# A change to a kernel

A Trainium2 kernel in Tile. Each change is traced through the code before it is run; then its result is given, and at the end why.

## The inputs

From the reference program:

~~~python
kernel_name = 'mk_adj_preln_d2_adj_64_eb52b3'
_drawn_inputs = setup_inputs
def setup_inputs(seed: int = 0):
    np.random.seed(seed)
    _w = jnp.asarray
    def _rec_inputs():
        import jax
        import jax.numpy as jnp
        _gk = jax.random.key(seed)
        x = -0.006082 + 1.001 * jax.random.normal(jax.random.fold_in(_gk, 1), (128, 128, 64), jnp.float32)
        _a = jax.random.bernoulli(jax.random.fold_in(_gk, 2), 0.0625, (128, 128, 128))
        _a = jnp.logical_or(_a, jnp.swapaxes(_a, -1, -2))
        _a = jnp.logical_or(_a, jnp.eye(128, dtype=bool))
        _af = _a.astype(jnp.float32)
        _af = _af * jax.random.uniform(jax.random.fold_in(_gk, 3), (128, 128, 128), jnp.float32, 0.05, 4.42607)
        adj = _af
        return x, adj
    x, adj = _rec_inputs()
    def _L0_gnn_setup():
        import jax, jax.numpy as jnp
        import numpy as np
        key = jax.random.key(seed)
        ks = jax.random.split(key, 6)
        B, N, F, H, O = (2, 512, 64, 192, 64)
        x = jax.random.normal(ks[0], (B, N, F), dtype=jnp.float32)
        adj = jax.random.normal(ks[1], (B, N, N), dtype=jnp.float32)
        W1 = jax.random.normal(ks[2], (2 * F, H), dtype=jnp.float32) * (1.0 / np.sqrt(2 * F))
        b1 = jax.random.normal(ks[3], (H,), dtype=jnp.float32) * 0.02
        W2 = jax.random.normal(ks[4], (H, O), dtype=jnp.float32) * (1.0 / np.sqrt(H))
        b2 = jax.random.normal(ks[5], (O,), dtype=jnp.float32) * 0.02
        return {'x': x, 'adj': adj, 'W1': W1, 'b1': b1, 'W2': W2, 'b2': b2}
    _L0_gnn_all = _L0_gnn_setup()
    _L0_gnn_in = {k: v for k, v in _L0_gnn_all.items() if k in ('W1', 'b1', 'W2', 'b2', )}
    del _L0_gnn_all
    def _L1_gnn_setup():
        import jax, jax.numpy as jnp
        import numpy as np
        B, N, F_IN, F_OUT = (32, 2048, 64, 64)
        key = jax.random.key(seed)
        k1, k2, k3 = jax.random.split(key, 3)
        vertices = jax.random.normal(k1, (B, N, F_IN), dtype=jnp.float32)
        g_mat = jax.random.uniform(k2, (B, N, N), dtype=jnp.float32)
        W = jax.random.normal(k3, (F_OUT, F_IN), dtype=jnp.float32) * (1.0 / np.sqrt(F_IN))
        return {'vertices': vertices, 'g_mat': g_mat, 'W': W}
    _L1_gnn_all = _L1_gnn_setup()
    _L1_gnn_in = {k: v for k, v in _L1_gnn_all.items() if k in ('W', )}
    del _L1_gnn_all
    return {
        "x": x,
        "adj": adj,
        "L0_gnn_W1": _L0_gnn_in["W1"],
        "L0_gnn_b1": _L0_gnn_in["b1"],
        "L0_gnn_W2": _L0_gnn_in["W2"],
        "L0_gnn_b2": _L0_gnn_in["b2"],
        "L1_gnn_W": _L1_gnn_in["W"],
    }
def setup_inputs(seed=0):
    import zlib
    import numpy as np
    out = dict(_drawn_inputs(seed))
    spreads = {}
    factors = {}
    for name, (base, spread) in spreads.items():
        noise = np.random.default_rng([zlib.crc32(name.encode()), seed]).standard_normal(out[name].shape)
        drawn = base * np.exp(spread * noise) if base else spread * noise
        out[name] = jnp.asarray(drawn.astype(out[name].dtype))
    for name, factor in factors.items():
        out[name] = (out[name] * factor).astype(out[name].dtype)
    return out
~~~

## The kernel

This version passes the check below. Parts that the changes do not touch are left out, as marked.

~~~python
from contextlib import ExitStack
import concourse.bass as bass
import concourse.tile as tile
from concourse import mybir
from concourse.masks import make_identity
from concourse._compat import with_exitstack
F32 = mybir.dt.float32
BF16 = mybir.dt.bfloat16
I32 = mybir.dt.int32
AF = mybir.ActivationFunctionType
ALU = mybir.AluOpType
AX = mybir.AxisListType
PSUM = bass.MemoryType.PSUM
BIG = 128.0
def dense_path(tc, x, adj, W1, b1, W2, b2, W, out):
    nc = tc.nc
    B, N, F = x.shape
    H = W1.shape[1]
    O = W2.shape[1]
    P = 128
    HC = H // 2
    NJ = 4
    EPS = 1e-5
    with ExitStack() as ctx:
        const = ctx.enter_context(tc.tile_pool(name="dconst", bufs=1))
        work = ctx.enter_context(tc.tile_pool(name="dwork", bufs=2))
        ps = ctx.enter_context(tc.tile_pool(name="dps", bufs=2, space=PSUM))
        ident = const.tile([P, P], F32, tag="dident", name="dident")
        make_identity(nc, ident)
        eps = const.tile([P, 1], F32, tag="deps", name="deps")
        nc.gpsimd.memset(eps, EPS)
        wa = const.tile([F, H], F32, tag="dwa", name="dwa")
        wb = const.tile([F, H], F32, tag="dwb", name="dwb")
        w2 = const.tile([HC, 2, O], F32, tag="dw2", name="dw2")
        b1c = const.tile([HC, 2], F32, tag="db1", name="db1")
        b2s = const.tile([P, O], F32, tag="db2", name="db2")
        wl = const.tile([O, F], F32, tag="dwl", name="dwl")
        wlt = const.tile([F, O], F32, tag="dwlt", name="dwlt")
# ... lines 39 to 44 left out
        pw = ps.tile([F, O], F32, tag="dsm", name="dpw")
        nc.tensor.transpose(pw, wl, ident[0:O, 0:O])
        nc.vector.tensor_copy(wlt, pw)
        def norm(src, tag):
            sm = work.tile([P, 1], F32, tag="dsmm", name=f"dsm{tag}")
            nc.vector.tensor_reduce(sm, src, AX.X, ALU.add)
            mean = work.tile([P, 1], F32, tag="dmean", name=f"dmean{tag}")
            nc.vector.tensor_scalar(mean, sm, 1.0 / F, None, ALU.mult)
            xc = work.tile([P, F], F32, tag="dxc", name=f"dxc{tag}")
            nc.vector.tensor_scalar(xc, src, mean, None, ALU.subtract)
            sq = work.tile([P, F], F32, tag="dsq", name=f"dsq{tag}")
            nc.vector.tensor_tensor(sq, xc, xc, ALU.mult)
            vs = work.tile([P, 1], F32, tag="dvs", name=f"dvs{tag}")
            nc.vector.tensor_reduce(vs, sq, AX.X, ALU.add)
            sd = work.tile([P, 1], F32, tag="dsd", name=f"dsd{tag}")
            nc.scalar.activation(sd, vs, AF.Sqrt, bias=eps, scale=1.0 / F)
            rs = work.tile([P, 1], F32, tag="drs", name=f"drs{tag}")
            nc.vector.reciprocal(rs, sd)
            h = work.tile([P, F], F32, tag=f"dh{tag}", name=f"dh{tag}")
            nc.vector.tensor_scalar(h, xc, rs, 0.0, ALU.mult, ALU.max)
            return h
        with tc.For_i(0, B, 1) as b:
            xt = work.tile([P, F], F32, tag="dx", name="dx")
            nc.sync.dma_start(xt, x[bass.ds(b, 1)].rearrange("b n f -> n (b f)"))
            at = work.tile([P, N], F32, tag="dadj", name="dadj")
            nc.sync.dma_start(at, adj[bass.ds(b, 1)].rearrange("b j k -> j (b k)"))
            mask = work.tile([P, N], F32, tag="dmask", name="dmask")
            nc.vector.tensor_scalar(mask, at, 0.0, None, ALU.is_gt)
            h = norm(xt, "a")
            pt = ps.tile([P, P], F32, tag="dsm", name="dpt")
            nc.tensor.transpose(pt[0:F, :], h, ident)
            hT = work.tile([F, N], F32, tag="dhT", name="dhT")
            nc.vector.tensor_copy(hT, pt[0:F, :])
            pt2 = ps.tile([P, P], F32, tag="dsm", name="dpt2")
            nc.tensor.transpose(pt2, at, ident)
            aT = work.tile([P, N], F32, tag="daT", name="daT")
            nc.vector.tensor_copy(aT, pt2)
            mT = work.tile([P, N], F32, tag="dmT", name="dmT")
            nc.vector.tensor_scalar(mT, aT, 0.0, None, ALU.is_gt)
            Aq, Cq, hm = [], [], []
            for c in range(2):
                hs = slice(c * HC, (c + 1) * HC)
                pa = ps.tile([P, P], F32, tag="dsm", name=f"dpa{c}")
                nc.tensor.matmul(pa[0:HC, :], wa[:, hs], hT, start=True, stop=False)
                nc.tensor.matmul(pa[0:HC, :], wb[:, hs], hT, start=False, stop=True)
                a = work.tile([HC, N], F32, tag=f"dA{c}", name=f"dA{c}")
                nc.vector.tensor_scalar(a, pa[0:HC, :], b1c[:, c : c + 1], None, ALU.add)
                pc = ps.tile([P, P], F32, tag="dsm", name=f"dpc{c}")
                nc.tensor.matmul(pc[0:HC, :], wb[:, hs], hT, start=True, stop=True)
                cc = work.tile([HC, N], F32, tag=f"dC{c}", name=f"dC{c}")
# ... lines 95 to 97 left out
                hm.append(work.tile([HC, N], F32, tag=f"dhm{c}", name=f"dhm{c}"))
            for jb in range(N // NJ):
                mk = ps.tile([HC, NJ, N], F32, tag="dmk", name=f"dmk{jb}")
# ... lines 101 to 110 left out
                for c in range(2):
                    t = work.tile([HC, NJ, N], F32, tag="dt", name=f"dt{jb}_{c}")
# ... lines 113 to 123 left out
            py = ps.tile([P, O], F32, tag="dy", name="dpy")
# ... lines 125 to 127 left out
            x1 = work.tile([P, F], F32, tag="dx1", name="dx1")
            nc.vector.tensor_tensor(x1, py, xt, ALU.add)
            h2 = norm(x1, "b")
            pg = ps.tile([P, P], F32, tag="dsm", name="dpg")
            nc.tensor.matmul(pg[0:F, :], h2, aT, start=True, stop=True)
            ag = work.tile([F, N], F32, tag="dag", name="dag")
            nc.vector.tensor_copy(ag, pg[0:F, :])
            po = ps.tile([P, O], F32, tag="dy", name="dpo")
            nc.tensor.matmul(po, ag, wlt, start=True, stop=True)
            ot = work.tile([P, O], F32, tag="dot", name="dot")
# ... lines 138 to 151 left out
):
    nc = tc.nc
    def mm(*args, **kw):
        return tc.keep_in_program_order(nc.tensor.matmul(*args, **kw))
    def tp(*args, **kw):
        return tc.keep_in_program_order(nc.tensor.transpose(*args, **kw))
    class Engine:
        held, planned = True, False
        def __init__(self, engine):
            self.engine = engine
        def __getattr__(self, name):
            f = getattr(self.engine, name)
            def call(*args, **kw):
                ins = f(*args, **kw)
                return tc.keep_in_program_order(ins) if Engine.held else ins
            return call
    vec, act, pool, sp = (Engine(e) for e in (nc.vector, nc.scalar, nc.gpsimd, nc.sync))
    B, N, F = x.shape
    H = W1.shape[1]
    O = W2.shape[1]
    P = 128
    G = 4
    NG = B // G
    D = 6
    E = 128
    Q = 4
    QN = N // Q
    JH = 64
    ND = D * JH
    C0 = 128
    C1 = H - C0
    K3 = 3 * QN
    EPS = 1e-5
    assert N == P and F == 64 and O == F and C1 == 64 and B == NG * G
    flag = ctx.enter_context(tc.tile_pool(name="flag", bufs=1))
    ovf = flag.tile([P, G], F32, tag="ovf", name="ovf")
    vec.memset(ovf, 0.0)
    ovi = flag.tile([1, 1], I32, tag="ovi", name="ovi")
    with ExitStack() as main:
        const = main.enter_context(tc.tile_pool(name="const", bufs=1))
        loads = main.enter_context(tc.tile_pool(name="loads", bufs=2))
        grp = main.enter_context(tc.tile_pool(name="grp", bufs=2))
        one = main.enter_context(tc.tile_pool(name="one", bufs=1))
        tmp = main.enter_context(tc.tile_pool(name="tmp", bufs=2))
        ps_g = main.enter_context(tc.tile_pool(name="ps_g", bufs=1, space=PSUM))
        ps_m = main.enter_context(tc.tile_pool(name="ps_m", bufs=1, space=PSUM))
        turns = {"g": 0, "m": 0}
        def buffer(kind, key, n):
            if Engine.planned:
                return BANKS[key]
            turns[kind] += 1
            return turns[kind] % n
        def gtile(name, key=None):
            i = buffer("g", key, 3)
            return ps_g.tile([P, 2, 512], F32, tag=f"g{i}", name=name)
        def mtile(name, key=None):
            i = buffer("m", key, 2)
            return ps_m.tile([P, 512], F32, tag=f"m{i}", name=name)
        eps = const.tile([P, 1], F32, tag="eps", name="eps")
        pool.memset(eps, EPS)
        first = const.tile([P, 1], F32, tag="first", name="first")
        act.activation(first, eps, AF.Sqrt)
        w2bd = const.tile([P, 2, O], F32, tag="w2bd", name="w2bd")
        wl1 = const.tile([P, P], F32, tag="wl1", name="wl1")
        ident = const.tile([P, P], F32, tag="ident", name="ident")
        make_identity(nc, ident)
        ones = const.tile([P, P], F32, tag="ones", name="ones")
        pool.memset(ones, 1.0)
        oneb = const.tile([P, P], BF16, tag="oneb", name="oneb")
        vec.memset(oneb, 1.0)
        negb = const.tile([P, 1], BF16, tag="negb", name="negb")
        vec.memset(negb, -1.0)
        id64 = const.tile([P, 4], F32, tag="id64", name="id64")
        vec.tensor_tensor(id64, ident[:, 0:4], ident[:, F : F + 4], ALU.add)
        upper = const.tile([P, P], F32, tag="upper", name="upper")
        pool.affine_select(
            upper, ones, pattern=[[1, P]], base=0, channel_multiplier=-1,
            compare_op=ALU.is_gt, fill=0.0,
        )
        trib = const.tile([P, P], BF16, tag="trib", name="trib")
        vec.scalar_tensor_tensor(trib, ident, BIG, upper, ALU.mult, ALU.add)
        triq = const.tile([P, P], BF16, tag="triq", name="triq")
        vec.memset(triq, 0.0)
# ... lines 235 to 237 left out
        triq3 = tmp.tile([P, Q, 3, QN], BF16, tag="u0", name="triq3", bufs=1)
        for part in range(3):
            vec.tensor_copy(
                triq3[:, :, part], triq.rearrange("p (q j) -> p q j", q=Q)
            )
        pool.memset(w2bd, 0.0)
        pool.memset(wl1, 0.0)
        iov = const.tile([P, E], F32, tag="iov", name="iov")
        pool.iota(
            iov, pattern=[[1, E]], base=0, channel_multiplier=0,
            allow_small_or_imprecise_dtypes=True,
        )
        identb = const.tile([P, P], BF16, tag="identb", name="identb")
        id32 = const.tile([P, QN], F32, tag="id32", name="id32")
        id3 = const.tile([P, QN], BF16, tag="id3", name="id3")
        upb = const.tile([P, P], BF16, tag="upb", name="upb")
        ioe = const.tile([P, E], F32, tag="ioe", name="ioe")
        def constants():
            vec.tensor_scalar(ioe, iov, BIG, None, ALU.add)
            vec.tensor_reduce(
                id32, ident.rearrange("p (q j) -> p j q", q=Q), AX.X, ALU.add
            )
            vec.tensor_copy(id3, id32)
        def constants2():
            vec.tensor_copy(identb, ident)
            vec.tensor_copy(upb, upper)
        w1 = const.tile([P, 2, H], F32, tag="w1", name="w1")
        w2a = const.tile([C0, O], F32, tag="w2a", name="w2a")
        w2h = const.tile([C0, O], F32, tag="w2h", name="w2h")
        wl1t = const.tile([P, P], F32, tag="wl1t", name="wl1t")
        b2s = const.tile([P, O], F32, tag="b2s", name="b2s")
        b1c = const.tile([P, 1], F32, tag="b1c", name="b1c")
        bias = const.tile([P, H + O], F32, tag="bias", name="bias")
        wp = const.tile([P, 2 * H + O], F32, tag="wp", name="wp")
        wab = wp[:, H : 2 * H]
        biasp = const.tile([P, H + O], BF16, tag="biasp", name="biasp")
        def weight_loads():
            act.dma_start(w2a, W2[0:C0, :])
            act.dma_start(b1c, b1[0:C0].unsqueeze(1))
            act.dma_start(bias[:, 0:H], b1.unsqueeze(0).to_broadcast([P, H]))
            act.dma_start(b2s, b2.unsqueeze(0).to_broadcast([P, O]))
            for p in range(2):
                s = slice(p * F, (p + 1) * F)
                sp.dma_start(w1[s], W1.rearrange("(t f) h -> f t h", t=2))
        def weight_loads2():
            for p in range(2):
                s = slice(p * F, (p + 1) * F)
                sp.dma_start(w2bd[s, p, :], W2[C0:H, :])
                sp.dma_start(wl1[s, s], W)
        b1x = tmp.tile([P, P], F32, tag="qj", name="b1x", bufs=1)
        wT = one.tile([P, P], F32, tag="wT", name="wT")
        def weights_a():
            vec.tensor_scalar(w2h, w2a, 0.5, None, ALU.mult)
            vec.tensor_copy(b1x, b1c.to_broadcast([P, P]))
        def weights_b():
            pbw = gtile("pbw")
            mm(pbw[:, 0, 0:O], b1x, w2h, start=True, stop=True)
            vec.tensor_tensor(wab, w1[:, 0], w1[:, 1], ALU.add)
            tp(pbw[:, 1, 0:P], wab[:, 0:C0], ident)
            vec.tensor_scalar(wp[:, 0:H], w1[:, 1], -1.0, None, ALU.mult)
            vec.tensor_copy(wT, pbw[:, 1, 0:P])
            return pbw
        def weights_b2(pbw):
            pc = mtile("pc")
            mm(pc[:, 0:O], wT, w2h, start=True, stop=True)
            vec.tensor_copy(wp[:, 2 * H : 2 * H + O], pc[:, 0:O])
            vec.tensor_tensor(bias[:, H : H + O], pbw[:, 0, 0:O], b2s, ALU.add)
        left = [bias]
        def weights_c(i):
            pt = one.tile([P, H + O], BF16, tag=f"bp{i}", name=f"bp{i}")
            vec.tensor_copy(pt, left[i])
            if i == 0:
                vec.tensor_scalar(biasp, pt, id64[:, i : i + 1], None, ALU.mult)
            else:
                vec.scalar_tensor_tensor(
                    biasp, pt, id64[:, i : i + 1], biasp, ALU.mult, ALU.add
                )
            if i < 2:
                left.append(one.tile([P, H + O], F32, tag=f"br{i}", name=f"br{i}"))
                vec.tensor_tensor(left[i + 1], left[i], pt, ALU.subtract)
        def weights_d(g):
            pl = mtile("pl")
            tp(pl[:, 0:P], wl1, ident)
            vec.tensor_copy(wl1t, pl[:, 0:P])
        groups: dict[int, dict] = {}
        def bc(t, n, axis):
            shape = list(t.shape)
            shape.insert(axis, n)
            return t.unsqueeze(axis).to_broadcast(shape)
        def norm_a(src, u):
            st = tmp.tile([P, G, 6], F32, tag="st", name=f"st{u}")
            mv = tmp.tile([P, G, 2], F32, tag="mv", name=f"mv{u}")
            for b in range(G):
                vec.bn_stats(st[:, b, :], src[:, b, :])
            for b in range(G):
                vec.bn_aggr(mv[:, b, :], st[:, b, :])
            return mv
        def norm_s(mv, u):
            sd = tmp.tile([P, G], F32, tag="sd", name=f"sd{u}")
            sq = act.activation(sd, mv[:, :, 1], AF.Sqrt, bias=eps)
            if u == "a1":
                tc.keep_in_program_order(sq)
            rs = tmp.tile([P, G], F32, tag="rs", name=f"rs{u}")
            vec.reciprocal(rs, sd)
            mr = tmp.tile([P, G], F32, tag="mr", name=f"mr{u}")
            vec.scalar_tensor_tensor(mr, mv[:, :, 0], -1.0, rs, ALU.mult, ALU.mult)
            return rs, mr
        def norm_b(src, mv, to, u, scales=None):
            rs, mr = scales or norm_s(mv, u)
            for b in range(G):
                act.activation(
                    to(b), src[:, b, :], AF.Relu, bias=mr[:, b : b + 1], scale=rs[:, b : b + 1]
                )
        def root(mv, u):
            sd = tmp.tile([P, G], F32, tag="sd", name=f"sd{u}")
            act.activation(sd, mv[:, :, 1], AF.Sqrt, bias=eps)
            return sd
        def scale(mv, sd, u):
            rs = tmp.tile([P, G], F32, tag="rs", name=f"rs{u}")
            vec.reciprocal(rs, sd)
            mr = tmp.tile([P, G], F32, tag="mr", name=f"mr{u}")
            vec.scalar_tensor_tensor(mr, mv[:, :, 0], -1.0, rs, ALU.mult, ALU.mult)
            return rs, mr
        def normed(to, src, scales, b):
            rs, mr = scales
            act.activation(to, src[:, b, :], AF.Relu, bias=mr[:, b : b + 1], scale=rs[:, b : b + 1])
        def stats_a(g):
            d = groups[g]
            d["mv"] = norm_a(d["x"], f"a{g}")
        def root_a(g):
            groups[g]["sd"] = root(groups[g]["mv"], f"a{g}")
        def scale_a(g):
            d = groups[g]
            d["scales"] = scale(d["mv"], d["sd"], f"a{g}")
            d["h"] = tmp.tile([P, 2, 2, F], F32, tag="h", name=f"h{g}", bufs=1)
        def norm1(g, b):
            d = groups[g]
            normed(d["h"][:, b % 2, b // 2, :], d["x"], d["scales"], b)
        def root_b(g):
            groups[g]["sd"] = root(groups[g]["mv"], f"b{g}")
        def scale_b(g):
            d = groups[g]
            d["scales"] = scale(d["mv"], d["sd"], f"b{g}")
            d["h2"] = tmp.tile([P, G, F], F32, tag="h2", name=f"h2{g}", bufs=1)
        def norm2(g, b):
            d = groups[g]
            normed(d["h2"][:, b, :], d["x1"], d["scales"], b)
        def load(g):
            d = groups[g] = {}
            d["x"] = loads.tile([P, G, F], F32, tag="x", name=f"x{g}", bufs=3)
            sp.dma_start(d["x"], x[g * G : (g + 1) * G].rearrange("b n f -> n b f"))
            d["adj"] = loads.tile([P, G, N], F32, tag="adj", name=f"adj{g}")
            sp.dma_start(d["adj"], adj[g * G : (g + 1) * G].rearrange("b j k -> j b k"))
        def keep_busy(tile, n):
            for _ in range(n):
                mm(tile, oneb, bc(oneb, 4, 1), start=True, stop=True, skip_group_check=True)
        def adj_pe(g):
            d = groups[g]
            pt = d["pt"] = mtile(f"pt{g}", "adj_pe")
            for b in range(G):
                tp(pt[:, b * N : (b + 1) * N], d["adj"][:, b, :], ident)
        def adj_act(g):
            d = groups[g]
            d["adjT"] = grp.tile([P, G, N], F32, tag="adjT", name=f"adjT{g}", bufs=4)
            act.activation(
                d["adjT"].rearrange("k b j -> k (b j)"), d["pt"], AF.Copy
            )
        def mask(g):
            d = groups[g]
            d["maskT"] = grp.tile([P, G, N], BF16, tag="maskT", name=f"maskT{g}", bufs=4)
            vec.tensor_scalar(d["maskT"], d["adjT"], 0.0, -1.0, ALU.is_gt, ALU.mult)
        def pre_norm(g):
            d = groups[g]
            d["h"] = tmp.tile([P, 2, 2, F], F32, tag="h", name=f"h{g}", bufs=1)
            norm_b(d["x"], d["mv"], lambda b: d["h"][:, b % 2, b // 2, :], f"a{g}", d.get("scales"))
        def rank_pe(g):
            d = groups[g]
            d["pq"] = mtile(f"pq{g}", "rank_pe")
            mm(
                d["pq"], triq, d["maskT"].rearrange("k b j -> k (b j)"), start=True, stop=True
            )
        def rank_act(g):
            d = groups[g]
            d["qs"] = grp.tile([P, G, N], BF16, tag="qs", name=f"qs{g}")
            qf = d["qs"].rearrange("k b j -> k (b j)")
            act.activation(qf, d["pq"], AF.Copy)
        def over(g):
            d = groups[g]
            d["ov"] = grp.tile([P, G, N], BF16, tag="ov", name=f"ov{g}")
            vec.tensor_scalar(d["ov"], d["qs"], float(D) + BIG, None, ALU.is_ge)
        def slot(g, i):
            d = groups[g]
            if i == 0:
                d["S"] = one.tile([P, D, G * N], BF16, tag="S", name=f"S{g}")
            vec.tensor_scalar(
                d["S"][:, i], d["qs"].rearrange("k b j -> k (b j)"),
                float(i) + BIG, None, ALU.is_equal,
            )
        def slots_dma(g):
            d = groups[g]
            d["S3"] = grp.tile([K3, Q, D, G * N], BF16, tag="S3", name=f"S3{g}")
            for q in range(Q):
                for part in range(3):
                    sp.dma_start(
                        d["S3"][part * QN : (part + 1) * QN, q],
                        d["S"][q * QN : (q + 1) * QN],
                    )
        def first_ranks(g, qp):
            d = groups[g]
            pk = gtile(f"pk{g}_{qp}")
            if qp == 0:
                d["q3"] = tmp.tile([K3, Q, G * N], BF16, tag="T", name=f"q3{g}", bufs=3)
            for i in range(2):
                q = 2 * qp + i
                mm(
                    pk[0:K3, i], triq3[:, q].rearrange("k t j -> k (t j)"),
                    d["maskT"].rearrange("k b j -> k (b j)"), start=True, stop=True,
                )
            act.activation(d["q3"][:, 2 * qp : 2 * qp + 2], pk[0:K3], AF.Copy)
        def first_slots(g, q):
            d = groups[g]
            if "S3" not in d:
                d["S3"] = grp.tile([K3, Q, D, G * N], BF16, tag="S3", name=f"S3{g}")
            for i in range(D):
                vec.tensor_scalar(
                    d["S3"][:, q, i], d["q3"][:, q], float(i) + BIG, None, ALU.is_equal
                )
        def hT_pe(g):
            d = groups[g]
            ph = d["ph"] = mtile(f"ph{g}", "hT_pe")
            for r in range(2):
                tp(
                    ph[:, r * N : (r + 1) * N],
                    d["h"][:, r].rearrange("n p f -> n (p f)"),
                    ident,
                )
        def hT_act(g):
            d = groups[g]
            d["hT"] = tmp.tile([P, 2, N], F32, tag="hT", name=f"hT{g}", bufs=1)
            act.activation(
                d["hT"].rearrange("p r n -> p (r n)"), d["ph"][:, 0 : 2 * N], AF.Copy
            )
        def count_pe(g):
            d = groups[g]
            pd = d["pd"] = mtile(f"pd{g}", "count_pe")
            for b in range(G):
                mm(
                    pd[:, b : b + 1], d["maskT"][:, b, :], negb, start=True, stop=True
                )
                mm(
                    pd[:, G + b : G + b + 1], d["ov"][:, b, :], oneb[:, 0:1], start=True, stop=True
                )
        def count_dve(g):
            d = groups[g]
            pd = d["pd"]
            d["dn"] = grp.tile([P, 2, G], F32, tag="dn", name=f"dn{g}")
            vec.tensor_copy(d["dn"].rearrange("j t b -> j (t b)"), pd[:, 0 : 2 * G])
            d["ns"] = grp.tile([P, G], F32, tag="ns", name=f"ns{g}")
            vec.scalar_tensor_tensor(
                d["ns"], pd[:, G : 2 * G], float(Q * D), d["dn"][:, 0], ALU.add, ALU.subtract
            )
            d["half"] = tmp.tile([P, G], F32, tag="half", name=f"half{g}")
            vec.tensor_scalar(
                d["half"], pd[:, G : 2 * G], -0.5, 0.5, ALU.mult, ALU.add
            )
            d["nb"] = tmp.tile([P, G], BF16, tag="nb", name=f"nb{g}")
            vec.tensor_copy(d["nb"], pd[:, G : 2 * G])
        def pp_pe(g, r, between=None):
            d = groups[g]
            if r == 0:
                d["ca"] = grp.tile([P, 3, 2, G, H], BF16, tag="ca", name=f"ca{g}")
                d["z"] = grp.tile([P, G, C0], F32, tag="z", name=f"z{g}")
                d["z1"] = grp.tile([P, 2, 2, C1], F32, tag="z1", name=f"z1{g}")
                d["e"] = grp.tile([P, G, O], F32, tag="e", name=f"e{g}", bufs=3)
            pp = d["pp", r] = gtile(f"pp{g}_{r}", f"pp_pe|{r}")
            for p in range(2):
                s = slice(p * F, (p + 1) * F)
                mm(
                    pp[:, p, 0 : 2 * H + O], d["hT"][s, r], wp[s, :],
                    start=True, stop=False, skip_group_check=True,
                )
            if between:
                between()
            for p in range(2):
                s = slice(p * F, (p + 1) * F)
                mm(
                    pp[:, p, H : 2 * H + O], oneb[s, :], biasp[s, :],
                    start=False, stop=True, skip_group_check=True,
                )
        def part(g, r, i):
            return groups[g]["ca"][:, i].rearrange("n t (p r) u -> n r p t u", p=2)[:, r]
        def both(g, r):
            return groups[g]["pp", r][:, :, 0 : 2 * H].rearrange("n p (t u) -> n p t u", t=2)
        def pp_ca(g, r):
            act.activation(part(g, r, 0), both(g, r), AF.Copy)
        def pp_z(g, r):
            d = groups[g]
            for p in range(2):
                b = 2 * p + r
                for to, us, f in (
                    (d["z"][:, b], slice(0, C0), AF.Abs),
                    (d["z1"][:, r, p], slice(C0, H), AF.Relu),
                ):
                    act.activation(to, both(g, r)[:, p, 1, us], f, scale=d["ns"][:, b : b + 1])
        def pp_e(g, r):
            d = groups[g]
            for p in range(2):
                b = 2 * p + r
                vec.scalar_tensor_tensor(
                    d["e"][:, b], d["pp", r][:, p, 2 * H : 2 * H + O], d["dn"][:, 0, b : b + 1],
                    d["x"][:, b], ALU.mult, ALU.add,
                )
        def pp_rest(g, r):
            d = groups[g]
            d["rest", r] = tmp.tile([P, 2, 2, H], F32, tag="rest", name=f"rest{g}_{r}")
            vec.tensor_tensor(d["rest", r], both(g, r), part(g, r, 0), ALU.subtract)
        def pp_second(g, r):
            act.activation(part(g, r, 1), groups[g]["rest", r], AF.Copy)
        def pp_third(g, r, engines=(pool, pool)):
            rest = groups[g]["rest", r]
            for t, engine in enumerate(engines):
                engine.tensor_tensor(
                    part(g, r, 2)[:, :, t], rest[:, :, t], part(g, r, 1)[:, :, t], ALU.subtract
                )
        def pre_proj(g, r, between=None):
            pp_pe(g, r, between)
            pp_ca(g, r)
            return (
                lambda: pp_rest(g, r), lambda: pp_z(g, r), lambda: pp_e(g, r),
                lambda: pp_second(g, r), lambda *engines: pp_third(g, r, engines),
            )
        def own_pe(g):
            d = groups[g]
            pa = d["pa"] = mtile(f"pa{g}", "own_pe")
            for n, (b, jhs) in enumerate(OWN):
                o = slice(n * N + jhs[0] * JH, n * N + jhs[-1] * JH + JH)
                for i in range(3):
                    mm(
                        pa[:, o], d["ca"][:, i, 1, b, 0:C0],
                        identb[:, jhs[0] * JH : jhs[-1] * JH + JH], start=i == 0, stop=i == 2,
                    )
        def own_dve(g):
            d = groups[g]
            d["at"] = grp.tile([P, len(OWN), N], F32, tag="at", name=f"at{g}")
            for n, (b, jhs) in enumerate(OWN):
                o = slice(jhs[0] * JH, jhs[-1] * JH + JH)
                vec.tensor_copy(d["at"][:, n, o], d["pa"][:, n * N + o.start : n * N + o.stop])
        def stack(g):
            d = groups[g]
            d["k3"] = grp.tile([K3, Q, 2, G, H], BF16, tag="k3", name=f"k3{g}")
            order = [(part, q) for part in range(3) for q in range(Q)]
            if g == 0:
                order = [(part, q) for qp in range(2) for part in range(3) for q in (2 * qp, 2 * qp + 1)]
            for part, q in order:
                sp.dma_start(
                    d["k3"][part * QN : (part + 1) * QN, q],
                    d["ca"][q * QN : (q + 1) * QN, part],
                )
        def edge_pe(g):
            d = groups[g]
            pv = d["pv"] = mtile(f"pv{g}", "edge_pe")
            mm(pv[:, 0:G], upb, d["nb"], start=True, stop=True)
            mm(pv[:, G : 2 * G], oneb, d["nb"], start=True, stop=True)
        def edge_dve(g):
            d = groups[g]
            pv = d["pv"]
            vec.tensor_tensor(ovf, ovf, pv[:, G : 2 * G], ALU.max)
            mid = tmp.tile([P, G], F32, tag="mid", name=f"mid{g}")
            vec.tensor_tensor(mid, d["half"], pv[:, 0:G], ALU.subtract)
            d["mid"] = mid
        def edge_abs(g, b):
            d = groups[g]
            if b == 0:
                d["et"] = tmp.tile([P, G, E], F32, tag="et", name=f"et{g}", bufs=1)
            act.activation(d["et"][:, b, :], iov, AF.Abs, bias=d["mid"][:, b : b + 1])
        def place_pe(g):
            d = groups[g]
            pj = d["pj"] = mtile(f"pj{g}", "place_pe")
            for b in range(G):
                mm(
                    pj[:, b * N : (b + 1) * N], d["ov"][:, b, :], trib,
                    start=b == 0, stop=False, skip_group_check=True,
                )
            mm(
                pj.rearrange("j (b k) -> j b k", b=G), upb, bc(d["nb"], N, 2),
                start=False, stop=True, skip_group_check=True,
            )
        def place_act(g):
            d = groups[g]
            d["qj"] = tmp.tile([P, G, N], BF16, tag="qj", name=f"qj{g}", bufs=1)
            act.activation(d["qj"].rearrange("j b k -> j (b k)"), d["pj"], AF.Copy)
        def edge_relu(g, b):
            d = groups[g]
            act.activation(
                d["et"][:, b, :], d["et"][:, b, :], AF.Relu, bias=d["half"][:, b : b + 1]
            )
        def edge_rows(g):
            d = groups[g]
            d["R"] = grp.tile([P, G, E], BF16, tag="R", name=f"R{g}")
            act.activation(d["R"], d["et"], AF.Relu, bias=ones[:, 0:1], scale=-1.0)
        def turn_pe(g):
            d = groups[g]
            pr = d["prt"] = mtile(f"prt{g}", "turn_pe")
            for b in range(G):
                mm(
                    pr[:, b * N : (b + 1) * N], d["R"][:, b, :], identb, start=True, stop=True
                )
        def turn_act(g):
            d = groups[g]
            d["RT"] = grp.tile([P, G, N], F32, tag="RT", name=f"RT{g}")
            act.activation(d["RT"].rearrange("e b j -> e (b j)"), d["prt"], AF.Copy, scale=-1.0)
        def find_pe(g):
            d = groups[g]
            pg = d["pgq"] = mtile(f"pgq{g}", "find_pe")
            for b in range(G):
                mm(
                    pg[:, b * E : (b + 1) * E], d["qj"][:, b, :], d["R"][:, b, :],
                    start=True, stop=True,
                )
        def find_dve(g):
            d = groups[g]
            d["S2"] = grp.tile([P, G, E], BF16, tag="S2", name=f"S2{g}")
            vec.tensor_tensor(
                d["S2"], d["pgq"].rearrange("k (b e) -> k b e", b=G), bc(ioe, G, 1), ALU.is_equal
            )
        def x_pe(g, r):
            d = groups[g]
            px = d["px", r] = mtile(f"px{g}_{r}", f"x_pe|{r}")
            for p in range(2):
                b = 2 * p + r
                for t, one_hot in enumerate(("S2", "R")):
                    for i in range(3):
                        mm(
                            px[:, p * H : (p + 1) * H], d[one_hot][:, b, :], d["ca"][:, i, t, b],
                            start=t + i == 0, stop=t + i == 3,
                        )
        def x_act(g, r):
            d = groups[g]
            if r == 0:
                d["X"] = grp.tile([P, G, H], F32, tag="X", name=f"X{g}", bufs=1)
            px = d["px", r]
            pxv = px[:, 0 : 2 * H].rearrange("e (p u) -> e p u", p=2)
            act.activation(d["X"][:, r::2, 0:C0], pxv[:, :, 0:C0], AF.Abs)
            act.activation(d["X"][:, r::2, C0:H], pxv[:, :, C0:H], AF.Relu)
        def slot_sum(g):
            d = groups[g]
            d["hs"] = tmp.tile([P, G, N], F32, tag="hs", name=f"hs{g}", bufs=1)
            for p in range(2):
                bs = slice(2 * p, 2 * p + 2)
                pool.tensor_tensor(
                    d["hs"][:, bs], d["hm0"][:, 0, bs], d["hm0"][:, 1, bs], ALU.add
                )
# ... lines 690 to 703 left out
        def sum0_dve(g):
            d = groups[g]
            ph = d["pe0"]
            d["u0"] = tmp.tile([P, G, N], F32, tag="u0", name=f"u0{g}", bufs=1)
            vec.tensor_tensor(
                d["u0"], d["hs"], ph.rearrange("h (b j) -> h b j", b=G), ALU.subtract
            )
# ... lines 711 to 724 left out
        def sum1_dve(g):
            d = groups[g]
            ph = d["pe1"]
            d["u1"] = tmp.tile([P, 2, N], F32, tag="u1", name=f"u1{g}", bufs=1)
            vec.tensor_tensor(
                d["u1"], d["hm1"], ph[:, 0 : 2 * N].rearrange("h (r j) -> h r j", r=2), ALU.subtract
            )
        def y_pe(g):
            d = groups[g]
            py = d["py"] = mtile(f"py{g}", "y_pe")
# ... lines 735 to 744 left out
        def x1_dve(g):
            d = groups[g]
            d["x1"] = grp.tile([P, G, F], F32, tag="x1", name=f"x1{g}")
            vec.tensor_tensor(
                d["x1"], d["py"][:, 0 : G * O].rearrange("j (b o) -> j b o", b=G), d["e"], ALU.add
            )
        def stats_b(g):
            d = groups[g]
            d["mv"] = norm_a(d["x1"], f"b{g}")
        def agg_pe(g):
            d = groups[g]
            pg = d["pga"] = mtile(f"pga{g}", "agg_pe")
            for b in (0, 2, 1, 3):
                p, r = b // 2, b % 2
                mm(
                    pg[p * F : (p + 1) * F, r * N : (r + 1) * N], d["h2"][:, b], d["adjT"][:, b],
                    start=True, stop=True,
                )
        def agg_act(g):
            d = groups[g]
            d["agg"] = tmp.tile([P, 2, N], F32, tag="agg", name=f"agg{g}", bufs=1)
            act.activation(
                d["agg"].rearrange("p r n -> p (r n)"), d["pga"][:, 0 : 2 * N], AF.Copy
            )
        def out_pe(g):
            d = groups[g]
            po = d["po"] = mtile(f"po{g}", "out_pe")
            por = po[:, 0 : G * O].rearrange("j (p r o) -> j r p o", p=2, r=2)
            for r in range(2):
                mm(por[:, r], d["agg"][:, r], wl1t, start=True, stop=True)
        def out_dve(g):
            d = groups.pop(g)
            po = d["po"]
            ot = tmp.tile([P, G, O], F32, tag="ot", name=f"ot{g}", bufs=1)
            vec.tensor_tensor(
                ot, po[:, 0 : G * O].rearrange("j (b o) -> j b o", b=G), d["x1"], ALU.add
            )
            sp.dma_start(out[g * G : (g + 1) * G].rearrange("b n o -> n b o"), ot)
        class Job:
            def __init__(self, g, t, kind, b, jh, qp):
                self.g, self.kind, self.b, self.jh, self.qp = g, kind, b, jh, qp
                self.gt = gtile(f"g{g}_{kind}_{b}_{jh}_{qp}", t)
                self.seeded = False
                if kind == 0:
                    self.parts = [(b, slice(0, C0), slice(0, P))]
                else:
                    self.parts = [
                        (2 * p + b, slice(C0, H), slice(p * C1, (p + 1) * C1)) for p in range(2)
                    ]
            def cols(self, rows, i):
                return self.gt[rows, i, 0:ND].rearrange("h (d j) -> h d j", d=D)
            def seed(self):
                self.seeded = True
                n = [b for b, _ in OWN].index(self.b)
                own = groups[self.g]["at"][:, n, self.jh * JH : (self.jh + 1) * JH]
                act.activation(
                    self.gt[:, :, 0:ND].rearrange("h i (d j) -> h i d j", d=D),
                    bc(bc(own, D, 1), 2, 1), AF.Copy,
                )
# ... lines 804 to 824 left out
            def drain(self):
# ... lines 826 to 828 left out
                if self.kind == 0:
                    if "hm0" not in d:
                        d["hm0"] = grp.tile([P, 2, G, N], F32, tag="hm0", name=f"hm0{g}")
# ... lines 832 to 838 left out
                if key not in d:
                    d[key] = tmp.tile([P, 2, 2 * D, JH], F32, tag="T", name=f"{key}_{g}", bufs=3)
# ... lines 841 to 850 left out
                if d[key + "n"] == 2:
                    if "hm1" not in d:
                        d["hm1"] = grp.tile([P, 2, N], F32, tag="hm1", name=f"hm1{g}")
# ... lines 854 to 857 left out
        OWN = ((0, (0, 1)), (2, (0,)))
        PLAN = {
# ... lines 860 to 883 left out
        PLAN0 = {
# ... lines 885 to 905 left out
            15: "pp_second|1|1 edge_rows|1 adj_pe|2",
            16: "pp_third|1|1 own_pe|1 own_dve|1",
            17: "adj_act|2 norm1|2|2",
            19: "stack|1 find_pe|1",
            20: "norm1|2|0",
            21: "mask|2",
            22: "find_dve|1 turn_pe|1",
            23: "seed|1 turn_act|1 rank_pe|2",
        }
        BANKS = {
            0: 1, 1: 0, 2: 1, 3: 2, 4: 1, 5: 0, 6: 0, 7: 1, 8: 0, 9: 1, 10: 2, 11: 0, 12: 1,
            13: 0, 14: 1, 15: 0, 16: 1, 17: 0, 18: 2, 19: 1, 20: 0, 21: 2, 22: 1, 23: 2,
            "adj_pe": 1, "agg_pe": 0, "count_pe": 0, "edge_pe": 0, "find_pe": 1, "hT_pe": 0,
            "out_pe": 0, "own_pe": 0, "place_pe": 0, "pp_pe|0": 2, "pp_pe|1": 2, "rank_pe":
            0, "sum0_pe": 1, "sum1_pe": 0, "turn_pe": 1, "x_pe|0": 0, "x_pe|1": 0, "y_pe": 1,
        }
        STEPS = {
            f.__name__: f
            for f in (
                load, adj_pe, adj_act, mask, rank_pe, rank_act, over, slot, slots_dma, hT_pe,
                hT_act, count_pe, count_dve, pp_pe, pp_ca, pp_z, pp_e, pp_rest, pp_second,
                pp_third, stack, own_pe, own_dve, edge_pe, edge_dve, edge_abs, edge_relu,
                edge_rows, place_pe, place_act, turn_pe, turn_act, find_pe, find_dve, x_pe, x_act,
                slot_sum, sum0_pe, sum0_dve, sum1_pe, sum1_dve, y_pe, x1_dve, stats_b, root_b,
# ... lines 930 to 933 left out
        def steps_of(plan, t):
            for word in plan.get(t, "").split():
                name, off, *args = word.split("|")
                yield name, int(off), *(int(a) for a in args)
        ORDER = [
            (0, 1, 0, 0), (0, 2, 0, 0), (0, 0, 1, 0), (0, 0, 1, 1),
# ... lines 940 to 945 left out
        T = len(ORDER)
        ORDER0 = []
        for jh in range(2):
            for qp in range(2):
                ORDER0 += [(0, b, jh, qp) for b in range(G)] + [(1, r, jh, qp) for r in range(2)]
        c0s = [a for a in ORDER if a[0] == 0]
        c1s = [a for a in ORDER if a[0] == 1]
        ORDERL = []
# ... lines 954 to 956 left out
        load(0)
        weight_loads()
        groups[0]["mv"] = norm_a(groups[0]["x"], "a0")
        constants2()
        groups[0]["scales"] = norm_s(groups[0]["mv"], "a0")
        weights_a()
        constants()
        adj_pe(0)
        pre_norm(0)
        adj_act(0)
        pb = weights_b()
        load(1)
        weight_loads2()
        hT_pe(0)
        hT_act(0)
        weights_b2(pb)
        mask(0)
        for i in range(3):
            weights_c(i)
        steps = [pre_proj(0, 0, lambda: first_ranks(0, 0))]
        first_slots(0, 0)
        steps[0][0]()
        steps += [pre_proj(0, 1, lambda: (rank_pe(0), rank_act(0), over(0)))]
        (residual, zs, es, second, third), (residual1, zs1, es1, second1, third1) = steps
        residual1()
        count_pe(0)
        count_dve(0)
        second()
        second1()
        third(pool, pool)
        third1(vec, vec)
        stack(0)
        first_slots(0, 1)
        adj_pe(1)
        adj_act(1)
        mask(1)
        stats_a(1)
        keep_busy(mtile("keep"), 14)
        zs()
        es()
        zs1()
        es1()
        first_ranks(0, 1)
        first_slots(0, 2)
        pre_norm(1)
        first_slots(0, 3)
        Engine.held = False
        ahead = {}
        def job(g, t):
            if (g, t) not in ahead:
                ahead[g, t] = Job(g, t, *orders(g)[t])
            return ahead[g, t]
        def orders(g):
            return ORDER0 if g == 0 else ORDERL if g == NG - 1 else ORDER
        for g in range(NG):
            Engine.held = Engine.planned = 1 <= g < NG - 1
            for t in range(T):
                job(g, t).fill()
                ahead.pop((g, t)).drain()
                for name, off, *args in steps_of(PLAN if g else PLAN0, t):
                    if name == "seed":
# ... lines 1018 to 1029 left out
        om = one.tile([P, 1], F32, tag="om", name="om")
        vec.tensor_reduce(om, ovf, AX.X, ALU.max)
        vec.tensor_scalar(ovi, om[0:1, :], float(E), None, ALU.is_gt)
    over = nc.values_load(ovi[0:1, 0:1], min_val=0, max_val=1)
    with tc.If(over > 0):
        dense_path(tc, x, adj, W1, b1, W2, b2, W, out)
_INS = ["x", "adj", "L0_gnn_W1", "L0_gnn_b1", "L0_gnn_W2", "L0_gnn_b2", "L1_gnn_W"]
_OUTS = [((128, 128, 64), "float32")]
def kernel(**inputs):
# ... lines 1039 to 1045 left out
    for name in _INS:
        a = _np.ascontiguousarray(inputs[name])
        arrays[f"in_{name}_dram"] = a
        args.append(nc.dram_tensor(f"in_{name}_dram", a.shape, _mybir.dt.from_np(a.dtype), kind="ExternalInput").ap())
    for i, (shape, dtype) in enumerate(_OUTS):
        dt = _mybir.dt.from_np(_np.dtype(dtype))
        args.append(nc.dram_tensor(f"out_{i}_dram", shape, dt, kind="ExternalOutput").ap())
# ... lines 1053 to 1058 left out
~~~

## The check

Each version is built for the chip and then run in the instruction-level simulator with its race detector on. The run must end, and the outputs must be finite and agree with the reference within bounds. A version can fail by a data race, a semaphore race, a deadlock, NaN or inf, wrong values, a read of memory that it has not written, or a refusal by the build. The simulator fills memory that was never written with NaN and refuses most reads of bytes that still belong to an earlier tile. Tile gives a tile its slot at its first write; tiles of one tag take their slots in the order in which the code first writes them, while other ready work may be reordered; a deadlock over slots is found when the kernel is built.

## Change 1, to the kernel above

~~~diff
--- before.py
+++ after.py
@@ -274,8 +274,8 @@
         def weight_loads():
             act.dma_start(w2a, W2[0:C0, :])
             act.dma_start(b1c, b1[0:C0].unsqueeze(1))
+            act.dma_start(b2s, b2.unsqueeze(0).to_broadcast([P, O]))
             act.dma_start(bias[:, 0:H], b1.unsqueeze(0).to_broadcast([P, H]))
-            act.dma_start(b2s, b2.unsqueeze(0).to_broadcast([P, O]))
             for p in range(2):
                 s = slice(p * F, (p + 1) * F)
                 sp.dma_start(w1[s], W1.rearrange("(t f) h -> f t h", t=2))
@@ -290,18 +290,20 @@
             vec.tensor_scalar(w2h, w2a, 0.5, None, ALU.mult)
             vec.tensor_copy(b1x, b1c.to_broadcast([P, P]))
         def weights_b():
-            pbw = gtile("pbw")
-            mm(pbw[:, 0, 0:O], b1x, w2h, start=True, stop=True)
+            pbw = mtile("pbw")
+            mm(pbw[:, P : P + O], b1x, w2h, start=True, stop=True)
             vec.tensor_tensor(wab, w1[:, 0], w1[:, 1], ALU.add)
-            tp(pbw[:, 1, 0:P], wab[:, 0:C0], ident)
+            tp(pbw[:, 0:P], wab[:, 0:C0], ident)
             vec.tensor_scalar(wp[:, 0:H], w1[:, 1], -1.0, None, ALU.mult)
-            vec.tensor_copy(wT, pbw[:, 1, 0:P])
             return pbw
-        def weights_b2(pbw):
-            pc = mtile("pc")
-            mm(pc[:, 0:O], wT, w2h, start=True, stop=True)
-            vec.tensor_copy(wp[:, 2 * H : 2 * H + O], pc[:, 0:O])
-            vec.tensor_tensor(bias[:, H : H + O], pbw[:, 0, 0:O], b2s, ALU.add)
+        def bias_b2(pbw):
+            vec.tensor_tensor(bias[:, H : H + O], pbw[:, P : P + O], b2s, ALU.add)
+        def weights_b1(pbw):
+            vec.tensor_copy(wT, pbw[:, 0:P])
+            groups["pc"] = mtile("pc")
+            mm(groups["pc"][:, 0:O], wT, w2h, start=True, stop=True)
+        def weights_b2():
+            vec.tensor_copy(wp[:, 2 * H : 2 * H + O], groups.pop("pc")[:, 0:O])
         left = [bias]
         def weights_c(i):
             pt = one.tile([P, H + O], BF16, tag=f"bp{i}", name=f"bp{i}")
@@ -319,7 +321,7 @@
             pl = mtile("pl")
             tp(pl[:, 0:P], wl1, ident)
             vec.tensor_copy(wl1t, pl[:, 0:P])
-        groups: dict[int, dict] = {}
+        groups: dict = {}
         def bc(t, n, axis):
             shape = list(t.shape)
             shape.insert(axis, n)
@@ -382,12 +384,17 @@
         def norm2(g, b):
             d = groups[g]
             normed(d["h2"][:, b, :], d["x1"], d["scales"], b)
-        def load(g):
+        def load_x(g):
             d = groups[g] = {}
             d["x"] = loads.tile([P, G, F], F32, tag="x", name=f"x{g}", bufs=3)
             sp.dma_start(d["x"], x[g * G : (g + 1) * G].rearrange("b n f -> n b f"))
+        def load_adj(g):
+            d = groups[g]
             d["adj"] = loads.tile([P, G, N], F32, tag="adj", name=f"adj{g}")
             sp.dma_start(d["adj"], adj[g * G : (g + 1) * G].rearrange("b j k -> j b k"))
+        def load(g):
+            load_x(g)
+            load_adj(g)
         def keep_busy(tile, n):
             for _ in range(n):
                 mm(tile, oneb, bc(oneb, 4, 1), start=True, stop=True, skip_group_check=True)
@@ -442,9 +449,9 @@
                         d["S3"][part * QN : (part + 1) * QN, q],
                         d["S"][q * QN : (q + 1) * QN],
                     )
-        def first_ranks(g, qp):
-            d = groups[g]
-            pk = gtile(f"pk{g}_{qp}")
+        def first_ranks_pe(g, qp):
+            d = groups[g]
+            pk = d["pk"] = gtile(f"pk{g}_{qp}")
             if qp == 0:
                 d["q3"] = tmp.tile([K3, Q, G * N], BF16, tag="T", name=f"q3{g}", bufs=3)
             for i in range(2):
@@ -453,7 +460,9 @@
                     pk[0:K3, i], triq3[:, q].rearrange("k t j -> k (t j)"),
                     d["maskT"].rearrange("k b j -> k (b j)"), start=True, stop=True,
                 )
-            act.activation(d["q3"][:, 2 * qp : 2 * qp + 2], pk[0:K3], AF.Copy)
+        def first_ranks_act(g, qp):
+            d = groups[g]
+            act.activation(d["q3"][:, 2 * qp : 2 * qp + 2], d["pk"][0:K3], AF.Copy)
         def first_slots(g, q):
             d = groups[g]
             if "S3" not in d:
@@ -954,52 +963,63 @@
         for i in range(4):
             ORDERL += c0s[3 * i : 3 * i + 3] + c1s[2 * i : 2 * i + 2]
         ORDERL += c0s[12:]
-        load(0)
+        load_x(0)
         weight_loads()
+        load_adj(0)
         groups[0]["mv"] = norm_a(groups[0]["x"], "a0")
-        constants2()
         groups[0]["scales"] = norm_s(groups[0]["mv"], "a0")
         weights_a()
-        constants()
-        adj_pe(0)
         pre_norm(0)
-        adj_act(0)
         pb = weights_b()
         load(1)
         weight_loads2()
+        bias_b2(pb)
+        weights_b1(pb)
+        weights_c(0)
         hT_pe(0)
+        adj_pe(0)
         hT_act(0)
-        weights_b2(pb)
+        adj_act(0)
+        weights_b2()
         mask(0)
-        for i in range(3):
-            weights_c(i)
-        steps = [pre_proj(0, 0, lambda: first_ranks(0, 0))]
+        weights_c(1)
+        weights_c(2)
+        pp_pe(0, 0, lambda: (turns.update(g=2), first_ranks_pe(0, 0)))
+        turns["g"] = 1
+        pp_pe(0, 1)
+        rank_pe(0)
+        pp_ca(0, 0)
+        pp_ca(0, 1)
+        pp_rest(0, 0)
+        pp_rest(0, 1)
+        pp_second(0, 0)
+        pp_second(0, 1)
+        pp_third(0, 0, (pool, pool))
+        pp_third(0, 1, (vec, vec))
+        rank_act(0)
+        first_ranks_act(0, 0)
+        stack(0)
+        over(0)
+        count_pe(0)
         first_slots(0, 0)
-        steps[0][0]()
-        steps += [pre_proj(0, 1, lambda: (rank_pe(0), rank_act(0), over(0)))]
-        (residual, zs, es, second, third), (residual1, zs1, es1, second1, third1) = steps
-        residual1()
-        count_pe(0)
         count_dve(0)
-        second()
-        second1()
-        third(pool, pool)
-        third1(vec, vec)
-        stack(0)
         first_slots(0, 1)
         adj_pe(1)
+        keep_busy(mtile("keep"), 9)
+        for r in range(2):
+            pp_z(0, r)
+            pp_e(0, r)
         adj_act(1)
+        turns["g"] = 2
+        first_ranks_pe(0, 1)
+        first_ranks_act(0, 1)
+        first_slots(0, 2)
         mask(1)
+        constants2()
+        constants()
         stats_a(1)
-        keep_busy(mtile("keep"), 14)
-        zs()
-        es()
-        zs1()
-        es1()
-        first_ranks(0, 1)
-        first_slots(0, 2)
+        first_slots(0, 3)
         pre_norm(1)
-        first_slots(0, 3)
         Engine.held = False
         ahead = {}
         def job(g, t):
~~~

### Trace

1. Hunks in order.
 - `weight_loads`: the `b2s` and `bias` DMAs swap on the ACT queue.
 - `weights_b`: `pbw` moves from a g tile to an m tile. The old `weights_b2`, with the `wT` copy of `weights_b`, is split into `bias_b2`, `weights_b1` (holding `groups["pc"]`) and `weights_b2`.
 - `groups` loses its type annotation.
 - `load` splits into `load_x` and `load_adj`.
 - `first_ranks` splits into `first_ranks_pe` and `first_ranks_act`, joined by `d["pk"]`.
 - The prologue is reordered, with `turns["g"]` set by hand, 9 busy matmuls for 14, and `constants`/`constants2` late.

2. Geometry of the new `pbw`. An m tile is `[P, 512]` F32, which is 2048 bytes, one bank. The product takes columns 128:192 and the transpose 0:128, so they are disjoint. Does the transpose damage the product? The product is closed (`start=True, stop=True`) before `tp`. The Trainium skill's PSUM page says a first matmul clears written-bits over the bank, not data, and nothing accumulates here later. DVE reads of this bank are ordered against `tp` by Tile. Closed.

3. m turns by hand (`turns % 2`, one buffer per tag): pbw 1→m1, pc 2→m0, ph0 3→m1, pt0 4→m0, pq0 5→m1, pd0 6→m0, pt1 7→m1, keep 8→m0.
 - ph0 needs pbw released. Its readers `bias_b2` and the `wT` copy are written before `hT_pe(0)`.
 - pq0 needs ph0 read (`hT_act(0)`, earlier). pd0 needs pt0 read (`adj_act(0)`, earlier). pt1 needs pq0 read (`rank_act(0)`, earlier). keep needs pd0 read (`count_dve(0)`, earlier).
 - pt0 needs pc read, but `weights_b2()` stands after `adj_pe(0)` and `adj_act(0)`. This is the odd one.

4. Is there a cycle through pt0? PE order: pbw product, `tp`, pc matmul, `hT_pe`, `adj_pe`. `adj_pe` waits for the DVE read of pc. DVE order before that read: `bias_b2`, `wT` copy, `weights_c(0)`, then `weights_b2`. Those need pbw, the pc matmul and loaded weights, all ahead of `adj_pe` on PE. `hT_pe` needs `pre_norm(0)` on ACT, which needs only the norm scales. ACT's next work is `hT_act`, fed by `hT_pe`, then `adj_act`. So DVE reaches the pc read without anything from `adj_pe`; then m0 frees, `adj_pe` runs, and `mask(0)` follows on DVE. With order kept per engine there is no cycle. Only if `keep_in_program_order` bound different engines into one order would it lock; the code applies it through one wrapper per engine and does not print its body. A residual risk remains.

5. g turns (`% 3`): pp00 1→g1; the lambda sets 2, so pk(0,0) is 3→g0; set to 1, pp01 is 2→g2; set to 2, pk(0,1) is 3→g0; first Job 4→g1, second g2, third g0.
 - pk(0,1) needs pk(0,0) read: `first_ranks_act(0, 0)` is written well before.
 - Job 0 needs pp00 free: `pp_ca`, `pp_rest`, `pp_z` and `pp_e` for r=0 are all in the prologue. pp01 likewise before Job 1.
 - The lambda runs after `gtile` has returned pp00's tile, so the update does not alter it. Closed.

6. `d["pk"]`: does the second call overwrite the handle before the first read? `first_ranks_act(0, 0)` precedes `first_ranks_pe(0, 1)`. `q3` is created at qp 0 and halves 0:2 and 2:4 are written before `first_slots` 0,1 and 2,3 respectively. Closed.

7. Values feeding `pp_pe`.
 - `wp[:, 2H:2H+O]` comes from `weights_b2`, its other columns from `weights_b`, all before `pp_pe(0, 0)`.
 - `bias[:, H:]` is written by `bias_b2` before `weights_c(0)` reads `left[0]`; `weights_c(1)` and `(2)` finish `biasp` before the matmuls. The three parts still run in order 0, 1, 2.
 - `hT` and `maskT` are written before their first reads. Closed by those lines.

8. Late constants. `identb` is read by `own_pe` and `turn_pe`, `upb` by `edge_pe` and `place_pe`, `ioe` by `find_dve`; none is called in the prologue. `count_pe` uses `negb` and `oneb`, set at the top; `keep_busy` uses `oneb`. `constants2()` and `constants()` stand before the job loop, so even readers in `fill` come later. Closed.

9. Cross-engine chain of the rest.
 - ACT: `pp_ca` twice, `pp_second` twice, `rank_act`, `first_ranks_act`, `pp_z`, `adj_act(1)`, `first_ranks_act(0,1)`. DVE: `pp_rest` twice, `pp_third(0,1)`, `over`, `first_slots(0,0)`, `count_dve`, `first_slots(0,1)`, `pp_e`.
 - `pp_second` needs `pp_rest`, `pp_third` needs `pp_second`, `over` needs `rank_act`, PE's `count_pe` needs `over`, `count_dve` needs `count_pe`, `pp_z` needs `ns`. Every arrow points forward in the text.
 - Pool's `pp_third(0, 0)` reads only SBUF. `rest` has two slots for two tiles. Closed.

10. Shared SBUF tags. `b1x` under `qj` is last read by the pbw matmul; `triq3` under `u0` by `first_ranks_pe(0, 1)`; both precede `place_act` and `sum0_dve`. `h0` (one slot) is last read by `hT_pe(0)` before `pre_norm(1)`. No new SBUF tile appears.

11. Names. `groups["pc"]` is popped before the loop, and only keyed lookups are printed. `load` still exists for `STEPS`. `first_ranks` is gone; the printed part of `STEPS` does not name it, the rest is left out. `residual`, `zs` and similar are no longer used.

12. Entry into the loop. m parity is flipped and g rotated (next Job g1, formerly g0). In group 0 the counters are only renamed cyclically, so distances between reuse stay equal. At the change to group 1, `BANKS` is fixed while carried tiles (`rank_pe|2`, the seeded Job) sit elsewhere. The carried Job 0 is filled and drained before step words of t=0, so its successor cannot precede its drain; the seeded Job is Job 1, whose fill on PE and drain on DVE need nothing that stands behind its successor's seed on ACT. For pq2 the reading step is in a left-out plan line; waits would be added, and no printed line closes a cycle.

13. Weighing: no missing writer, illegal operand or unordered access emerges. The riskiest access is pt0 taking m0 ahead of the pc read in the text; `weights_b2` on DVE, depending only on earlier PE work, releases it. The bank shift at group 1 is second. The forecast is a pass, with deadlock as the main alternative.

Verdict before the run: it passes the check (chance of passing: 75 in 100).

### Result

The version passed the check. It also gave the right result on a Trainium2 chip.

## Why change 1 passed

A near version deadlocked:

~~~text
DeadlockException: Deadlock detected!
Tile pp0_1_226 (needed by I-227, InstMatmult from kernel.py::155) is waiting for a slot of tag 'g2' of pool 'ps_g' (bufs=1); all of that tag's slots are held by pk0_0_220.
If the tiles on a line above must be live at the same time, raise bufs= for their tag or give some of them another tag.
  line 1074, in kernel: with _tile.TileContext(nc) as tc:
~~~

From that version to this one:

~~~diff
--- before.py
+++ after.py
@@ -985,6 +985,5 @@
         weights_c(1)
         weights_c(2)
-        turns["g"] = 0
-        pp_pe(0, 0, lambda: first_ranks_pe(0, 0))
+        pp_pe(0, 0, lambda: (turns.update(g=2), first_ranks_pe(0, 0)))
         turns["g"] = 1
         pp_pe(0, 1)
@@ -1012,5 +1011,5 @@
             pp_e(0, r)
         adj_act(1)
-        turns["g"] = -1
+        turns["g"] = 2
         first_ranks_pe(0, 1)
         first_ranks_act(0, 1)
~~~

The easiest place to break is the g slot of `pk0_0`. In the new prologue it is written inside `pp_pe(0, 0, ...)` but read only by `first_ranks_act(0, 0)`, which ACT reaches after `pp_ca(0, 1)`. It must therefore not hold the slot that `pp0_1` needs.

`turns.update(g=2)` makes pk0_0 turn 3, slot g0. `pp0_0` has g1 (turn 1), and `turns["g"] = 1` gives `pp0_1` turn 2, slot g2.

In the near version nothing moved the counter between pp0_0 and pk0_0, so pk0_0 fell on turn 2, slot g2, the same slot as pp0_1. The message says exactly this: pp0_1_226 waits for g2, held by pk0_0_220. The likely loop, from the code: pp0_1's matmul waits for `first_ranks_act(0, 0)` to free g2; the `act` wrapper keeps that behind `pp_ca(0, 1)`; and that copy reads pp0_1. The message names the pair, not these ACT steps.

The other differing lines are inert for slots. Without `turns["g"] = 0` the counter is still 0 at `pp_pe(0, 0, ...)`, since no g tile comes earlier in this version, and -1 and 2 both give g0 next, and g1 to the first Job.

The deciding rule comes from the message and the code: a bufs=1 slot's holder must be readable to its end without the tile that waits for it.

The trace in hindsight. The forecast was right. Step 5 decided it: pp00 on g1, pk(0,0) on g0, pp01 on g2, so pk(0,0) and pp01, both live across `pp_ca(0, 1)`, never share a slot. It listed these slots without asking what would happen if pk(0,0) shared pp01's; step 13 put pt0 on m0 first instead, and step 9 gave the ACT order that makes the g2 collision fatal.

One detail of step 1 is wrong, without effect on the forecast: `groups` does not lose its annotation, which is only loosened from `dict[int, dict]` to `dict`. 

The pass settles step 4's doubt about `keep_in_program_order` and step 12's about the change to `BANKS` at group 1 for this version. Step 4 rested on an unprinted body, step 11 on the left-out part of `STEPS`, and step 12 on left-out plan lines.

To carry over. When a prologue delays the copy that empties a single-buffer PSUM tile past another tile's reader on the same held engine, recount the rotating tags and check that the later tile does not get the slot the delayed one still holds.
